# A change to a kernel

A Trainium2 kernel in raw Bass. Each change is traced through the code before it is run; then its result is given, and at the end why.

## The inputs

From the reference program:

~~~python
kernel_name = 'mk_prb_d1_jaxref_r4_0d889c'
_drawn_inputs = setup_inputs
def setup_inputs(seed: int=0):
    np.random.seed(seed)
    _w = jnp.asarray
    def _L0_attn_setup():
        import jax, jax.numpy as jnp
        import numpy as np
        B, S, E, H = (2, 512, 512, 16)
        NOPE, ROPE, VD = (128, 64, 128)
        QH = NOPE + ROPE
        LORA = 128
        ROPE_THETA = 10000.0
        EPS = 1e-06
        def _rope(xp, cos, sin):
            d2 = xp.shape[-1] // 2
            x1, x2 = (xp[..., :d2], xp[..., d2:])
            return jnp.concatenate([x1 * cos - x2 * sin, x2 * cos + x1 * sin], axis=-1)
        key = jax.random.key(seed)
        ks = jax.random.split(key, 5)
        sd = lambda n: 1.0 / np.sqrt(n)
        return {'x': jax.random.normal(ks[0], (B, S, E), jnp.float32), 'wq': jax.random.normal(ks[1], (E, H * QH), jnp.float32) * sd(E), 'wkv_a': jax.random.normal(ks[2], (E, LORA + ROPE), jnp.float32) * sd(E), 'wkv_b': jax.random.normal(ks[3], (LORA, H * (NOPE + VD)), jnp.float32) * sd(LORA), 'wo': jax.random.normal(ks[4], (H * VD, E), jnp.float32) * sd(H * VD), 'kv_norm_scale': jnp.ones((LORA,), jnp.float32)}
    _L0_attn_in = _L0_attn_setup()
    def _L0_ffn_setup():
        import math
        import jax, jax.numpy as jnp
        import numpy as np
        DIM = 512
        RANK = 8
        B, T = (4, 1024)
        def _orthogonal(key, n):
            a = jax.random.normal(key, (n, n), dtype=jnp.float32)
            q, r = jnp.linalg.qr(a)
            q = q * jnp.sign(jnp.diagonal(r))[None, :]
            return q
        key = jax.random.key(seed)
        kx, kf = jax.random.split(key)
        x = jax.random.normal(kx, (B, T, DIM), dtype=jnp.float32)
        fkeys = jax.random.split(kf, RANK)
        factors = jnp.stack([_orthogonal(fkeys[r], DIM) * (r + 1) ** (-0.5) for r in range(RANK)])
        bias = jnp.zeros((DIM,), dtype=jnp.float32)
        return {'x': x, 'factors': factors, 'bias': bias}
    _L0_ffn_in = _L0_ffn_setup()
    _d = {'L0_attn_x': _L0_attn_in['x'], 'L0_attn_wq': _L0_attn_in['wq'], 'L0_attn_wkv_a': _L0_attn_in['wkv_a'], 'L0_attn_wkv_b': _L0_attn_in['wkv_b'], 'L0_attn_wo': _L0_attn_in['wo'], 'L0_attn_kv_norm_scale': _L0_attn_in['kv_norm_scale'], 'L0_ffn_factors': _L0_ffn_in['factors'], 'L0_ffn_bias': _L0_ffn_in['bias']}
    _x0 = _d['L0_attn_x']
    _d['L0_attn_x'] = jax.random.normal(jax.random.fold_in(jax.random.key(seed), 1), (1, 2048, 512), dtype=_x0.dtype)
    del _x0
    return _d
def setup_inputs(seed=0):
    import zlib
    import numpy as np
    out = dict(_drawn_inputs(seed))
    spreads = {'L0_attn_kv_norm_scale': (1.0, 0.2), 'L0_ffn_bias': (0.0, 0.1)}
    factors = {}
    for name, (base, spread) in spreads.items():
        noise = np.random.default_rng([zlib.crc32(name.encode()), seed]).standard_normal(out[name].shape)
        drawn = base * np.exp(spread * noise) if base else spread * noise
        out[name] = jnp.asarray(drawn.astype(out[name].dtype))
    for name, factor in factors.items():
        out[name] = (out[name] * factor).astype(out[name].dtype)
    return out
~~~

## The kernel

This version passes the check below. Parts that the changes do not touch are left out, as marked.

~~~python
from contextlib import ExitStack
import numpy as np
import concourse.bass as bass
from concourse import mybir
F32, F32R = mybir.dt.float32, mybir.dt.float32r
F16, BF16 = mybir.dt.float16, mybir.dt.bfloat16
ALU = mybir.AluOpType
ACT = mybir.ActivationFunctionType
AX_X = mybir.AxisListType.X
P = 128
S, E, H = 2048, 512, 16
NOPE, ROPE, VD, LORA, RANK = 128, 64, 128, 128, 8
QH, HALF = NOPE + ROPE, ROPE // 2
CH = 512
NT, NC, KE, QT = S // P, S // CH, E // P, CH // P
SCALE = QH ** -0.5
FIRST = [sum(QT * (i + 1) for i in range(c)) for c in range(NC + 1)]
HT = FIRST[NC]
BT = 2 * HT
LAG, AHEAD = 2, 22
NB = H // 2
NEG = -1.0e30
HEADROOM = float(np.log(32.0)) / SCALE
PERIOD = {"tile": BT, "unit": 2 * NC, "head": 2}
def where(tile):
    h, s = divmod(tile, HT)
    c = max(c for c in range(NC) if FIRST[c] <= s)
    return h, c, s - FIRST[c], h * NC + c
class Silent:
    def then_inc(self, *a, **k):
        return self
    matmul = transpose = activation = tensor_copy = tensor_tensor = tensor_scalar = then_inc
    tensor_reduce = tensor_tensor_reduce = scalar_tensor_tensor = reciprocal = memset = then_inc
    bn_stats = bn_aggr = affine_select = dma_start = wait_ge = then_inc
class Counts:
    def __init__(self, sems):
        self.sems = sems
        self.at = {(part, s): {} for part in ("pre", "body", "last") for s in sems}
        self.total = {k: 0 for k in self.at}
        self.dry, self.part, self.it, self.seen, self.own = True, None, 0, {}, None
    def bias(self, s):
        return max(0, self.total["body", s] - self.total["pre", s])
    def begin(self, part, it):
        self.part, self.it, self.seen = part, it, {}
    def inc(self, ins, s, key, n=1):
        if self.dry:
            self.total[self.part, s] += n
            self.at[self.part, s][key] = self.total[self.part, s]
        ins.then_inc(self.sems[s], n)
    def wait(self, eng, s, key):
        if self.dry:
            return
        name, scope, index = key[:3]
        earlier = (name, scope, index + PERIOD[scope]) + tuple(key[3:])
        pre, body = self.total["pre", s], self.total["body", s]
        here = self.at[self.part, s]
        if self.part == "pre":
            if key not in here:
                raise KeyError((s, key))
            offset, done = self.bias(s), here[key]
        else:
            offset = self.bias(s) + pre
            if key in here:
                done = here[key]
            elif earlier in self.at["body", s]:
                done = self.at["body", s][earlier] - body
            else:
                raise KeyError((self.part, s, key))
        if self.seen.get(s, -10 ** 9) >= done:
            return
        self.seen[s] = done
        if self.part == "body":
            eng.wait_ge(self.sems[s], self.it * body + (offset + done))
            if self.own:
                eng.sem_inc(self.own, 1)
        else:
            eng.wait_ge(self.sems[s], offset + done + (body * (NB - 1) if self.part == "last" else 0))
    def wait_all(self, eng, part):
        for s in self.sems:
            n = self.bias(s) + self.total["pre", s]
            if part == "last":
                n += body_n(self, s)
            if n:
                eng.wait_ge(self.sems[s], n)
def body_n(counts, s):
    return counts.total["body", s] * (NB - 1) + counts.total["last", s]
def build(nc, x, wq, wkv_a, wkv_b, wo, kvs, factors, bias, rope_t, rope_n, out):
    ctx = ExitStack()
    with ctx:
        def sb(name, shape, dt):
            return ctx.enter_context(nc.sbuf_tensor(name, shape, dt))
# ... lines 92 to 98 left out
        vL = sb("vL", [P, NT, LORA], F16)
        acc = sb("acc", [P, NT, E], F32)
# ... lines 101 to 113 left out
        esum = sb("esum", [P, 2, CH], F32)
        oH = sb("oH", [P, CH], F32R)
        oL = sb("oL", [P, CH], F32R)
        junk = sb("junk", [P, CH], BF16)
        gmax = sb("gmax", [P, NC, QT * NC], F32)
        rmax = sb("rmax", [P, 2, QT], F32)
        rden = sb("rden", [P, QT], F32)
        ident = sb("ident", [P, P], F32)
        identr = sb("identr", [P, P], F32R)
# ... lines 123 to 129 left out
        mv = sb("mv", [P, NT, 2], F32)
        rstd = sb("rstd", [P, 2, NT], F32)
        ssq = sb("ssq", [P, 3, NT], F32)
        ps = ctx.enter_context(nc.psum_tensor("ps", [P, 8, CH], F32))
        SB, GB, OB, MB = 0, 2, 4, 6
# ... lines 135 to 146 left out
        stash = nc.dram_tensor("rope_stash", [NC, 2, P, CH], F32).ap()
# ... lines 148 to 153 left out
        sems = {n: ctx.enter_context(nc.semaphore("s_" + n)) for n in names}
        cn = Counts(sems)
        idle = {w: ctx.enter_context(nc.semaphore("idle_" + w)) for w in ("dve", "sp")}
        wait, inc = cn.wait, cn.inc
        misc = {"n": 0}
        def f(ap):
            return ap.bitcast(F32)
        def three(e, o, a, b, first=True, last=True):
            e.matmul(o, a[0], b[0], start=first, stop=False)
            e.matmul(o, a[0], b[1], start=False, stop=False)
            return e.matmul(o, a[1], b[0], start=False, stop=last)
        def bank(e, who, key, previous):
            n = misc["n"]
            misc["n"] += 1
            if who == "pe" and previous[n % 2] is not None:
                wait(e, "free", previous[n % 2])
            previous[n % 2] = key
            return ps[:, MB + n % 2, :]
        prev = {"v": [None, None]}
        def split(e, who, key, src, hi, lo):
            if who == "act":
                wait(e, "M", key)
                inc(e.activation(hi, src, ACT.Copy), "hi", key)
            if who == "dve":
                wait(e, "hi", key)
                inc(e.tensor_tensor(lo, src, f(hi), ALU.subtract), "free", key)
        def constants(e, who):
            k = ("const", "unit", 0)
            if who == "pool":
# ... lines 183 to 187 left out
                inc(e.memset(ident[:, :], 0.0), "pool", ("zero", "unit", 0))
                wait(e, "pool", ("zero", "unit", 0))
                e.affine_select(out=ident[:, :], in_=ident[:, :], compare_op=ALU.not_equal, fill=1.0,
                                base=0, pattern=[[-1, P]], channel_multiplier=1)
# ... lines 192 to 195 left out
            if who == "dve":
                e.memset(f(kR5[HALF * 2:HALF * 3, :]), 1.0)
                wait(e, "pool", k)
                e.tensor_copy(identr[:, :], ident[:, :])
                inc(e.tensor_copy(upper[:, :], umask), "free", k)
        def first_loads(e, who):
            k = ("ld", "unit", 0)
            if who == "sp":
# ... lines 204 to 207 left out
                for c in range(1, NC):
# ... lines 209 to 212 left out
                    if c == 1:
                        e.dma_start(ropen[:, :, :, :], rope_n).then_inc(sems["d_c"], 16)
                        e.dma_start(scl[:, :], kvs.rearrange("(p a) -> p a", a=1)).then_inc(sems["d_c"], 16)
                        cn_add("d_c", k, 32)
                        inc(e.dma_start(biasb, bias.rearrange("(a n) -> a n", a=1).broadcast_to([P, E])
                                        ), "d_c", k, 16)
        def cn_add(s, key, n):
            if cn.dry:
                cn.total[cn.part, s] += n
                cn.at[cn.part, s][key] = cn.total[cn.part, s]
        def split_wa(e, who):
            k = ("wa", "unit", 0)
            if who == "act":
                wait(e, "d_w", ("ld", "unit", 0))
                inc(e.activation(wa[0], wa_f, ACT.Copy), "hi", k)
            if who == "dve":
                wait(e, "hi", k)
                inc(e.tensor_tensor(wa[1], wa_f, f(wa[0]), ALU.subtract), "free", k)
        def norm_stats(e, who, c):
            ts = slice(QT * c, QT * c + QT)
            if who == "dve":
# ... lines 234 to 238 left out
                for t in range(QT * c, QT * c + QT):
                    ins = e.bn_aggr(mv[:, t, :], stats[:, t, :])
                inc(ins, "free", ("var", "unit", c))
                wait(e, "hi", ("sd", "unit", c))
                inc(e.reciprocal(rstd[:, 1, ts], rstd[:, 0, ts]), "free", ("rstd", "unit", c))
            if who == "act":
                wait(e, "pool", ("const", "unit", 0))
                wait(e, "free", ("var", "unit", c))
                inc(e.activation(rstd[:, 0, ts], mv[:, ts, 1], ACT.Sqrt, bias=eps[:, 0:1]), "hi",
                    ("sd", "unit", c))
        def transpose_x(e, who, t):
            k = ("xt", "unit", t)
            b = bank(e, who, k, prev["v"])
            xn = esum[:, t % 2, :]
            if who == "dve":
                wait(e, "free", ("rstd", "unit", t // QT))
                if t >= 2:
                    wait(e, "M", ("xt", "unit", t - 2))
                inc(e.tensor_scalar(xn, acc[:, t, :], mv[:, t, 0:1], rstd[:, 1, t:t + 1],
                                    ALU.subtract, ALU.mult), "free", ("xn", "unit", t))
            if who == "pe":
                wait(e, "pool", ("const", "unit", 0))
                wait(e, "free", ("xn", "unit", t))
                for k4 in range(KE):
                    ins = e.transpose(b[:, k4 * P:(k4 + 1) * P], xn[:, k4 * P:(k4 + 1) * P], ident[:, :])
                inc(ins, "M", k)
            if who == "pool":
                wait(e, "d_c", ("ld", "unit", 0))
                wait(e, "free", ("xn", "unit", t))
                inc(e.tensor_tensor(acc[:, t, :], acc[:, t, :], biasb, ALU.add), "pool",
                    ("bias", "unit", t))
            cols = slice(t * P, t * P + P)
            split(e, who, k, b.rearrange("p (k n) -> p k n", k=KE), xTh[:, :, cols], xTl[:, :, cols])
        def latent(e, who, p2):
            k = ("kva", "unit", p2)
            b = bank(e, who, k, prev["v"])[:, 0:2 * QH].rearrange("p (t n) -> p t n", t=2)
# ... lines 275 to 279 left out
            if who == "pe":
                wait(e, "free", ("wa", "unit", 0))
                wait(e, "free", ("xt", "unit", 2 * p2 + 1))
                for i in range(2):
                    cols = slice((2 * p2 + i) * P, (2 * p2 + i + 1) * P)
# ... lines 285 to 313 left out
                inc(e.tensor_tensor(ktmp[:, 1, :, :], lo, sin, ALU.mult), "free", k)
                wait(e, "free", k)
                e.tensor_tensor(r1, r1, ktmp[:, 0, :, :], ALU.subtract)
                inc(e.tensor_tensor(r2, r2, ktmp[:, 1, :, :], ALU.add), "free", ("rope", "unit", p2))
                wait(e, "free", ("rope", "unit", p2))
                inc(e.tensor_copy(kk[:, :, LORA + ROPE:2 * P], kk[:, :, LORA:LORA + ROPE]), "free",
                    ("kk", "unit", p2))
# ... lines 321 to 368 left out
        def split_ff(e, who):
            for k4 in range(KE):
                k = ("ff", "unit", k4)
                if who == "act":
                    wait(e, "pool", ("fac", "unit", RANK * KE - KE + k4))
                    inc(e.activation(ff[0][:, k4, :], fsum[k4], ACT.Copy), "hi", k)
                if who == "dve":
                    wait(e, "hi", k)
                    inc(e.tensor_tensor(ff[1][:, k4, :], fsum[k4], f(ff[0][:, k4, :]), ALU.subtract),
                        "free", k)
# ... lines 379 to 394 left out
        def head0():
            return cn.it * 2
        def load(e, who, kind, h, after):
            if who != "sp":
                return
# ... lines 400 to 415 left out
        def load_kv(e, who, h, first=False):
            if who == "sp":
                if first:
                    wait(e, "free", ("rope", "unit", NT // 2 - 1))
                else:
                    wait(e, "M", ("wvt", "head", h - 1))
                inc(e.dma_start(wkv[:, :], wkv_b[:, bass.ds((head0() + h) * 2 * P, 2 * P)]), "d_wkv",
                    ("wkv", "head", h), 16)
            if who == "dve":
                wait(e, "d_c", ("ld", "unit", 0)) if cn.part == "pre" else None
                wait(e, "d_wkv", ("wkv", "head", h))
                inc(e.tensor_scalar(wkv[:, :], wkv[:, :], scl[:, 0:1], None, ALU.mult), "free",
                    ("kvs", "head", h))
        def wq_transpose(e, who, h):
            k = ("tq", "head", h)
            b = bank(e, who, k, prev["v"])
            if who == "pe":
                wait(e, "d_wst", ("wq", "head", h))
                for k4 in range(KE):
                    ins = e.transpose(b[:, k4 * P:(k4 + 1) * P], wst[:, k4, :], ident[:, :])
                inc(ins, "M", k)
            if who == "act" and not (cn.part == "pre"):
                wait(e, "M", ("wvo", "head", h - 1))
            split(e, who, k, b.rearrange("p (k n) -> p k n", k=KE), wX[0][:, :, :], wX[1][:, :, :])
        def wk_transpose(e, who, h):
            k = ("tk", "head", h)
            b = bank(e, who, k, prev["v"])[:, 0:P]
            if who == "pe":
                wait(e, "free", ("kvs", "head", h))
                inc(e.transpose(b, wkv[:, 0:P], ident[:, :]), "M", k)
            split(e, who, k, b, wKT[0][:, :], wKT[1][:, :])
        def w_abs(e, who, h):
            k = ("wabs", "head", h)
            b = bank(e, who, k, prev["v"])
            if who == "pe":
                wait(e, "free", ("tq", "head", h))
                wait(e, "free", ("tk", "head", h))
                for k4 in range(KE):
                    ins = three(e, b[:, k4 * P:(k4 + 1) * P], [w[:, k4, :] for w in wX],
                                [w[:, :] for w in wKT])
                inc(ins, "M", k)
            split(e, who, k, b.rearrange("p (k n) -> p k n", k=KE), wAbs[0][:, :, :], wAbs[1][:, :, :])
        def w_pe(e, who, h):
            k = ("pew", "head", h)
            if who == "act":
                wait(e, "d_wst", ("wpe", "head", h))
                if cn.part != "pre":
                    wait(e, "M", ("pe", "unit", (h - 2) * NC + NC - 1))
                inc(e.activation(wPe[0][:, :, :], wst[:, :, :], ACT.Copy), "hi", k)
            if who == "dve":
                wait(e, "hi", k)
                inc(e.tensor_tensor(wPe[1][:, :, :], wst[:, :, :], f(wPe[0][:, :, :]), ALU.subtract),
                    "free", k)
        def wv_transpose(e, who, h):
            k = ("wvt", "head", h)
            b = bank(e, who, k, prev["v"])[:, 0:P]
            if who == "pe":
                wait(e, "free", ("kvs", "head", h))
                inc(e.transpose(b, wkv[:, P:2 * P], ident[:, :]), "M", k)
            split(e, who, k, b, wVT[0][:, :], wVT[1][:, :])
        def w_o(e, who, h):
            k = ("wos", "head", h)
            if who == "act":
                wait(e, "d_wst", ("wo", "head", h))
                wait(e, "M", ("wabs", "head", h) if cn.part == "pre" else ("wabs", "head", h))
                inc(e.activation(wX[0][:, :, :], wst[:, :, :], ACT.Copy), "hi", k)
            if who == "dve":
                wait(e, "hi", k)
                inc(e.tensor_tensor(wX[1][:, :, :], wst[:, :, :], f(wX[0][:, :, :]), ALU.subtract),
                    "free", k)
        def w_vo(e, who, h):
            k = ("wvo", "head", h)
            b = bank(e, who, k, prev["v"])
            if who == "pe":
                wait(e, "free", ("wos", "head", h))
                ins = three(e, b, [w[:, :] for w in wVT], [w[:, :, :].rearrange("p k n -> p (k n)") for w in wX])
                inc(ins, "M", k)
            split(e, who, k, b, wVo[0][:, :], wVo[1][:, :])
# ... lines 494 to 505 left out
                wait(e, "S", last_tile(u - NC))
            split(e, who, k, b, q[:, c, 0, :], q[:, c, 1, :])
        def last_tile(u):
            h, c = divmod(u, NC)
            return ("s", "tile", h * HT + FIRST[c + 1] - 1)
        def load_table(e, who, u, *after):
            if who == "sp":
                for a in after:
                    wait(e, *a)
                c = u % NC
                inc(e.dma_start(tab[:, :, :], rope_t[:, :, c * CH:(c + 1) * CH]), "d_tab",
                    ("tab", "unit", u), 16)
# ... lines 518 to 534 left out
                inc(e.tensor_tensor(sin[ROPE:P, :], b[0:ROPE, :], sin[ROPE:P, :], ALU.mult), "free", k)
# ... lines 536 to 549 left out
                    wait(e, "S", last_tile(u - NC))
                fill(e, u, [tab[:, i, :] for i in range(2)], 0)
        def fill(e, u, lohi, b):
            c = u % NC
            lo, hi = lohi
            for half in range(2):
                src = slice((2 * half + b) * HALF, (2 * half + b + 1) * HALF)
                dst = half * HALF
                e.dma_start(f(q[dst:dst + HALF, c, 2, :]), hi[src, :]).then_inc(sems[f"d_q{c}"], 16)
                e.dma_start(f(q[dst:dst + HALF, c, 3, :]), hi[src, :]).then_inc(sems[f"d_q{c}"], 16)
                cn_add(f"d_q{c}", None, 32)
                inc(e.dma_start(f(q[ROPE + dst:ROPE + dst + HALF, c, 2, :]), lo[src, :]), f"d_q{c}",
                    ("qr", "unit", u), 16)
        def q_rope_second(e, who, u):
            if who == "sp":
                wait(e, "d_stash", ("pe", "unit", u - NC))
                wait(e, "S", last_tile(u - NC))
                fill(e, u, [stash[u % NC, i] for i in range(2)], 1)
        def group(e, who, g):
            h, c, j, u = where(g)
            t, kg = divmod(j, c + 1)
# ... lines 571 to 575 left out
            if who == "pe":
                if not (cn.part == "pre" and g < 2):
                    wait(e, "max", ("g", "tile", g - 2))
                if j == 0:
                    wait(e, "free", ("q", "unit", u))
                e.matmul(b, q[:, c, 0, qs], kTh[:, ks], start=True, stop=False)
                if j == 0:
                    wait(e, f"d_q{c}", ("qr", "unit", u))
                inc(e.matmul(b, q[0:ROPE, c, 2, qs], kR4[0:ROPE, ks], start=False, stop=True), "G", k)
            if who == "dve":
                if not (cn.part == "pre" and g < 1):
                    wait(e, "max", ("g", "tile", g - 1))
                wait(e, "G", k)
                if kg < c:
# ... lines 590 to 592 left out
                        e.sem_inc(idle["dve"], 1)
                    inc(e.tensor_tensor_reduce(out=junk[:, 0:n], in0=b, in1=cmask[:, CH - n:CH], scale=1.0,
                                               scalar=NEG, op0=ALU.add, op1=ALU.max, accum_out=m), "max", k)
        def max_row(e, who, u):
            h, c = divmod(u, NC)
            k = ("mT", "unit", u)
            b = bank(e, who, k, prev["v"])[0:QT, 0:P]
            gm = gmax[:, u % NC, :].rearrange("p (t g) -> p t g", t=QT)[:, :, 0:c + 1]
            if who == "dve":
                wait(e, "max", ("g", "tile", h * HT + FIRST[c + 1] - 1))
                inc(e.tensor_reduce(rmax[:, 0, :], gm, AX_X, ALU.max), "free", ("rm", "unit", u))
                wait(e, "free", ("rm", "unit", u))
                inc(e.tensor_scalar(rmax[:, 1, :], rmax[:, 0, :], -1.0, HEADROOM, ALU.mult, ALU.add),
                    "free", ("nm", "unit", u))
                wait(e, "M", k)
                qq = q[ROPE:ROPE + QT, c, 3, :].rearrange("p (t n) -> p t n", t=QT)
                inc(e.tensor_tensor(qq, b.unsqueeze(1).broadcast_to([QT, QT, P]),
                                    ident[0:QT, 0:QT].unsqueeze(2).broadcast_to([QT, QT, P]), ALU.mult),
                    "free", k)
            if who == "pe":
                wait(e, "free", ("nm", "unit", u))
                inc(e.transpose(b, rmax[:, 1, :], ident[:, :]), "M", k)
        def scores(e, who, T):
            h, c, j, u = where(T)
            k = ("s", "tile", T)
            n0 = max(0, j - QT * c) * P
            b = ps[:, SB + T % 2, n0:CH]
            ks = slice(j * P, j * P + P)
            x2, x4 = T % 2, T % 4
            if who == "pe":
                if not (cn.part == "pre" and T < 2):
                    wait(e, "exp", ("s", "tile", T - 2))
                if j == 0:
                    wait(e, "free", ("mT", "unit", u))
                three(e, b, [kTh[:, ks], kTl[:, ks]], [q[:, c, 0, n0:], q[:, c, 1, n0:]], True, False)
                if j >= QT * c:
                    e.matmul(ps[:, SB + T % 2, n0:n0 + P], identr[:, :], upper[:, :], start=False, stop=False)
                e.matmul(b, kR4[:, ks], q[:, c, 2, n0:], start=False, stop=False)
                inc(e.matmul(b, kR5[0:ROPE + QT, ks], q[0:ROPE + QT, c, 3, n0:], start=False, stop=True),
                    "S", k)
            if who == "act":
                if not (cn.part == "pre" and T < 2):
                    wait(e, "sum", ("s", "tile", T - 2))
                    wait(e, "Pl", ("s", "tile", T - 2))
                wait(e, "S", k)
                inc(e.activation(ex[:, x2, n0:], b, ACT.Exp, scale=SCALE), "exp", k)
                if not (cn.part == "pre" and T < 4):
                    wait(e, "PV", ("s", "tile", T - 4))
                wait(e, "exp", k)
                inc(e.activation(pH[:, x4, n0:], ex[:, x2, n0:], ACT.Copy), "Ph", k)
            if who == "pool":
                wait(e, "Ph", k)
                inc(e.tensor_tensor(pL[:, x4, n0:], ex[:, x2, n0:], pH[:, x4, n0:], ALU.subtract), "Pl", k)
        def row_sum(e, who, T):
            h, c, j, u = where(T)
            n0 = max(0, j - QT * c) * P
            if who == "dve":
                k = ("s", "tile", T)
                wait(e, "exp", k)
                es = esum[:, u % 2, n0:]
                if j == 0:
                    inc(e.tensor_copy(es, ex[:, T % 2, n0:]), "sum", k)
                else:
                    wait(e, "sum", ("s", "tile", T - 1))
                    inc(e.tensor_tensor(es, es, ex[:, T % 2, n0:], ALU.add), "sum", k)
        def values(e, who, T):
            h, c, j, u = where(T)
            n0 = max(0, j - QT * c) * P
            if who == "pe":
                k = ("s", "tile", T)
                if j == 0:
                    wait(e, "free", ("o", "unit", u - 2))
                wait(e, "Pl", k)
                inc(three(e, ps[:, OB + u % 2, n0:], [vH[:, j, :], vL[:, j, :]],
                          [pH[:, T % 4, n0:], pL[:, T % 4, n0:]], j == 0, j == QT * (c + 1) - 1), "PV", k)
        def read_output(e, who, u):
            h, c = divmod(u, NC)
            k = ("o", "unit", u)
            b = ps[:, OB + u % 2, :]
            if who == "act":
                wait(e, "PV", ("s", "tile", h * HT + FIRST[c + 1] - 1))
                wait(e, "M", ("out", "unit", u - 1, QT - 1))
                inc(e.activation(oH[:, :], b, ACT.Copy), "hi", k)
            if who == "dve":
                wait(e, "hi", k)
                inc(e.tensor_tensor(oL[:, :], b, f(oH[:, :]), ALU.subtract), "free", k)
        def denominators(e, who, u):
# ... lines 680 to 683 left out
                wait(e, "sum", ("s", "tile", h * HT + FIRST[c + 1] - 1))
# ... lines 685 to 688 left out
            if who == "dve":
                wait(e, "M", k)
                wait(e, "free", ("o", "unit", u))
                inc(e.reciprocal(rden[:, :], b), "free", k)
        def head_output(e, who, u, t):
            h, c = divmod(u, NC)
            k = ("out", "unit", u, t)
# ... lines 696 to 710 left out
        def prologue():
            yield constants,
            yield first_loads,
            yield split_wa,
            for c in range(NC):
                yield norm_stats, c
                for t in range(QT * c, QT * c + QT):
                    yield transpose_x, t
                    for i in range(2 * t, 2 * t + 2):
                        yield factor, i
                for p2 in range(2 * c, 2 * c + 2):
                    yield latent, p2
                for p2 in range(2 * c, 2 * c + 2):
                    yield keys, p2
            yield split_ff,
            yield load, "q", 0, ("pool", ("bias", "unit", NT - 1))
            yield load_kv, 0, True
            for t in range(NT):
                yield ffn, t
            yield wq_transpose, 0
            yield load, "pe", 0, ("M", ("tq", "head", 0))
            yield wk_transpose, 0
            yield w_abs, 0
            yield w_pe, 0
            yield load, "o", 0, ("free", ("pew", "head", 0))
            yield load_table, 0, ("M", ("kT", "unit", NT // 2 - 1)), ("pool", ("vL", "unit", NT // 2 - 1))
            for c in range(NC):
                yield q_latent, c
                yield q_rope, c
                yield load_table, c + 1 if c < NC - 1 else 2 * NC, (f"d_q{c}", ("qr", "unit", c))
            yield w_o, 0
            yield wv_transpose, 0
            yield load, "q", 1, ("free", ("wos", "head", 0))
            yield load_kv, 1
            for g in range(AHEAD):
                yield group, g
                for u in range(2):
                    if g == FIRST[u + 1]:
                        yield max_row, u
            for T in range(LAG):
                yield scores, T
            yield row_sum, 0
        def slots(last):
            for T in range(BT):
                h, c, j, u = where(T)
                s = T % HT
                more = not last or h == 0
                yield values, T
                if not last or T + LAG < BT:
                    yield scores, T + LAG
                if not last or T + AHEAD < BT:
                    yield group, T + AHEAD
                if not last or T + 1 < BT:
                    yield row_sum, T + 1
                for uu in range(2, 2 * NC + 2):
                    hh, cc = divmod(uu, NC)
                    if hh * HT + FIRST[cc + 1] == T + AHEAD and not (last and uu >= 2 * NC):
                        yield max_row, uu
                if j == QT * (c + 1) - 1:
                    yield read_output, u
                if s == 0:
                    yield w_vo, h
                if more:
                    if s == 1:
                        yield wq_transpose, h + 1
                        if h == 1:
                            yield load, "pe", 2, ("M", ("tq", "head", 2))
                        else:
                            yield load, "o", 1, ("M", ("tq", "head", 1))
                    if s == 2:
                        yield wk_transpose, h + 1
                        yield w_abs, h + 1
                    if s == 4 and h == 1:
                        yield w_pe, 2
                        yield load, "o", 2, ("free", ("pew", "head", 2))
                    for cc, at in enumerate((6, 12, 24, 38)):
                        if s == at:
                            uu = (h + 1) * NC + cc
                            yield q_latent, uu
                            if h == 1:
                                yield q_rope, uu
                                yield load_table, uu + 1 if cc < NC - 1 else 4 * NC, \
                                    (f"d_q{cc}", ("qr", "unit", uu))
                            else:
                                yield q_rope_second, uu
                    if s == 30:
                        yield w_o, h + 1
                        yield wv_transpose, h + 1
                        if not last:
                            yield load, "q", h + 2, ("free", ("wos", "head", h + 1))
                            yield load_kv, h + 2
                if j == QT * (c + 1) - 1:
                    yield denominators, u
                    for t in range(QT):
                        yield head_output, u, t
        parts = {"pre": list(prologue()), "body": list(slots(False)), "last": list(slots(True))}
        whos = ("pe", "act", "dve", "pool", "sp")
        def run(e, who, part, it):
            cn.begin(part, it)
            misc["n"] = {"pre": 0, "body": start["body"], "last": start["last"]}[part]
            prev["v"] = {"pre": [None, None], "body": tail["body"], "last": tail["last"]}[part][:]
            for step, *args in parts[part]:
                step(e, who, *args)
        start, tail = {"body": 0, "last": 0}, {"body": [None, None], "last": [None, None]}
        for part in ("pre", "body", "last"):
            for who in whos:
                run(Silent(), who, part, 0)
            used = misc["n"]
            if part == "pre":
                start["body"] = used % 2
            if part == "body":
                assert (used - start["body"]) % 2 == 0
                start["last"] = start["body"]
                past = [(k[0], k[1], k[2] - PERIOD[k[1]]) + tuple(k[3:]) for k in prev["v"]]
                tail["body"] = tail["last"] = past
        cn.dry = False
        block = ctx.enter_context(nc.Block())
        owner = {"pe": "S G PV M", "act": "exp hi Ph", "dve": "sum max free", "pool": "Pl pool",
                 "sp": " ".join(n for n in names if n.startswith("d_"))}
        def whole(e, who):
            cn.own = idle["sp"] if who == "sp" else None
            for s in owner[who].split():
                if cn.bias(s):
                    e.sem_inc(sems[s], cn.bias(s))
            run(e, who, "pre", 0)
            cn.wait_all(e, "pre")
            with e.Fori(0, NB - 1) as it:
                run(e, who, "body", it)
            run(e, who, "last", NB - 1)
        @block.tensor
        def _(e):
            whole(e, "pe")
        @block.scalar
        def _(e):
            whole(e, "act")
        @block.vector
        def _(e):
            whole(e, "dve")
        @block.gpsimd
        def _(e):
            whole(e, "pool")
        @block.sync
        def _(e):
            whole(e, "sp")
            cn.wait_all(e, "last")
def rope_tables():
    inv = (1.0 / np.float32(10000.0) ** (np.arange(0, ROPE, 2, dtype=np.float32) / np.float32(ROPE)))
    ang = (np.arange(S, dtype=np.float32)[:, None] * inv.astype(np.float32)).astype(np.float32)
    cos, sin = np.cos(ang), np.sin(ang)
    by_row = np.empty((P, 2, S), np.float32)
    by_row[:, 0] = np.tile(cos.T, (4, 1))
    by_row[:, 1] = np.concatenate([-sin.T, -sin.T, sin.T, sin.T])
    by_pos = np.stack([cos, sin], 1).reshape(NT, P, 2, HALF).transpose(1, 0, 2, 3)
    return by_row, np.ascontiguousarray(by_pos)
def kernel(L0_attn_x, L0_attn_wq, L0_attn_wkv_a, L0_attn_wkv_b, L0_attn_wo, L0_attn_kv_norm_scale,
# ... lines 866 to 875 left out
    ins = [nc.dram_tensor(n + "_in", a.shape, F32, kind="ExternalInput").ap() for n, a in arrays.items()]
    out = nc.dram_tensor("layer_out", (S, E), F32, kind="ExternalOutput").ap()
# ... lines 878 to 881 left out
~~~

## The check

Each version is built for the chip and then run in the instruction-level simulator with its race detector on. The run must end, and the outputs must be finite and agree with the reference within bounds. A version can fail by a data race, a semaphore race, a deadlock, NaN or inf, wrong values, a read of memory that it has not written, or a refusal by the build. The simulator fills memory that was never written with NaN and refuses most reads of bytes that still belong to an earlier tile.

## Change 1, to the kernel above

~~~diff
--- before.py
+++ after.py
@@ -17,7 +17,7 @@
 FIRST = [sum(QT * (i + 1) for i in range(c)) for c in range(NC + 1)]
 HT = FIRST[NC]
 BT = 2 * HT
-LAG, AHEAD = 2, 22
+LAG, AHEAD = 3, 22
 NB = H // 2
 NEG = -1.0e30
 HEADROOM = float(np.log(32.0)) / SCALE
@@ -116,7 +116,7 @@
         oL = sb("oL", [P, CH], F32R)
         junk = sb("junk", [P, CH], BF16)
         gmax = sb("gmax", [P, NC, QT * NC], F32)
-        rmax = sb("rmax", [P, 2, QT], F32)
+        rmax = sb("rmax", [P, 2, 2, QT], F32)
         rden = sb("rden", [P, QT], F32)
         ident = sb("ident", [P, P], F32)
         identr = sb("identr", [P, P], F32R)
@@ -155,7 +155,7 @@
         cn = Counts(sems)
         idle = {w: ctx.enter_context(nc.semaphore("idle_" + w)) for w in ("dve", "sp")}
         wait, inc = cn.wait, cn.inc
-        misc = {"n": 0}
+        misc, bank_of = {"n": 0}, {}
         def f(ap):
             return ap.bitcast(F32)
         def three(e, o, a, b, first=True, last=True):
@@ -163,12 +163,14 @@
             e.matmul(o, a[0], b[1], start=False, stop=False)
             return e.matmul(o, a[1], b[0], start=False, stop=last)
         def bank(e, who, key, previous):
-            n = misc["n"]
-            misc["n"] += 1
-            if who == "pe" and previous[n % 2] is not None:
-                wait(e, "free", previous[n % 2])
-            previous[n % 2] = key
-            return ps[:, MB + n % 2, :]
+            if who == "pe":
+                n = misc["n"]
+                misc["n"] += 1
+                if previous[n % 2] is not None:
+                    wait(e, "free", previous[n % 2])
+                previous[n % 2] = key
+                bank_of[cn.part, key] = n % 2
+            return ps[:, MB + bank_of[cn.part, key], :]
         prev = {"v": [None, None]}
         def split(e, who, key, src, hi, lo):
             if who == "act":
@@ -239,23 +241,27 @@
                 for t in range(QT * c, QT * c + QT):
                     ins = e.bn_aggr(mv[:, t, :], stats[:, t, :])
                 inc(ins, "free", ("var", "unit", c))
-                wait(e, "hi", ("sd", "unit", c))
-                inc(e.reciprocal(rstd[:, 1, ts], rstd[:, 0, ts]), "free", ("rstd", "unit", c))
             if who == "act":
                 wait(e, "pool", ("const", "unit", 0))
                 wait(e, "free", ("var", "unit", c))
                 inc(e.activation(rstd[:, 0, ts], mv[:, ts, 1], ACT.Sqrt, bias=eps[:, 0:1]), "hi",
                     ("sd", "unit", c))
+        def norm_scale(e, who, c):
+            ts = slice(QT * c, QT * c + QT)
+            if who == "dve":
+                wait(e, "hi", ("sd", "unit", c))
+                inc(e.reciprocal(rstd[:, 1, ts], rstd[:, 0, ts]), "free", ("rstd", "unit", c))
+        def normalize(e, who, t):
+            if who == "dve":
+                wait(e, "free", ("rstd", "unit", t // QT))
+                if t >= 2:
+                    wait(e, "M", ("xt", "unit", t - 2))
+                inc(e.tensor_scalar(esum[:, t % 2, :], acc[:, t, :], mv[:, t, 0:1], rstd[:, 1, t:t + 1],
+                                    ALU.subtract, ALU.mult), "free", ("xn", "unit", t))
         def transpose_x(e, who, t):
             k = ("xt", "unit", t)
             b = bank(e, who, k, prev["v"])
             xn = esum[:, t % 2, :]
-            if who == "dve":
-                wait(e, "free", ("rstd", "unit", t // QT))
-                if t >= 2:
-                    wait(e, "M", ("xt", "unit", t - 2))
-                inc(e.tensor_scalar(xn, acc[:, t, :], mv[:, t, 0:1], rstd[:, 1, t:t + 1],
-                                    ALU.subtract, ALU.mult), "free", ("xn", "unit", t))
             if who == "pe":
                 wait(e, "pool", ("const", "unit", 0))
                 wait(e, "free", ("xn", "unit", t))
@@ -421,8 +427,10 @@
                     wait(e, "M", ("wvt", "head", h - 1))
                 inc(e.dma_start(wkv[:, :], wkv_b[:, bass.ds((head0() + h) * 2 * P, 2 * P)]), "d_wkv",
                     ("wkv", "head", h), 16)
-            if who == "dve":
-                wait(e, "d_c", ("ld", "unit", 0)) if cn.part == "pre" else None
+        def scale_kv(e, who, h):
+            if who == "dve":
+                if cn.part == "pre":
+                    wait(e, "d_c", ("ld", "unit", 0))
                 wait(e, "d_wkv", ("wkv", "head", h))
                 inc(e.tensor_scalar(wkv[:, :], wkv[:, :], scl[:, 0:1], None, ALU.mult), "free",
                     ("kvs", "head", h))
@@ -593,17 +601,20 @@
                         e.sem_inc(idle["dve"], 1)
                     inc(e.tensor_tensor_reduce(out=junk[:, 0:n], in0=b, in1=cmask[:, CH - n:CH], scale=1.0,
                                                scalar=NEG, op0=ALU.add, op1=ALU.max, accum_out=m), "max", k)
+        def max_column(e, who, u):
+            h, c = divmod(u, NC)
+            gm = gmax[:, u % NC, :].rearrange("p (t g) -> p t g", t=QT)[:, :, 0:c + 1]
+            if who == "dve":
+                wait(e, "max", ("g", "tile", h * HT + FIRST[c + 1] - 1))
+                inc(e.tensor_reduce(rmax[:, u % 2, 0, :], gm, AX_X, ALU.max), "free", ("rm", "unit", u))
+                wait(e, "free", ("rm", "unit", u))
+                inc(e.tensor_scalar(rmax[:, u % 2, 1, :], rmax[:, u % 2, 0, :], -1.0, HEADROOM, ALU.mult, ALU.add),
+                    "free", ("nm", "unit", u))
         def max_row(e, who, u):
             h, c = divmod(u, NC)
             k = ("mT", "unit", u)
             b = bank(e, who, k, prev["v"])[0:QT, 0:P]
-            gm = gmax[:, u % NC, :].rearrange("p (t g) -> p t g", t=QT)[:, :, 0:c + 1]
-            if who == "dve":
-                wait(e, "max", ("g", "tile", h * HT + FIRST[c + 1] - 1))
-                inc(e.tensor_reduce(rmax[:, 0, :], gm, AX_X, ALU.max), "free", ("rm", "unit", u))
-                wait(e, "free", ("rm", "unit", u))
-                inc(e.tensor_scalar(rmax[:, 1, :], rmax[:, 0, :], -1.0, HEADROOM, ALU.mult, ALU.add),
-                    "free", ("nm", "unit", u))
+            if who == "dve":
                 wait(e, "M", k)
                 qq = q[ROPE:ROPE + QT, c, 3, :].rearrange("p (t n) -> p t n", t=QT)
                 inc(e.tensor_tensor(qq, b.unsqueeze(1).broadcast_to([QT, QT, P]),
@@ -611,7 +622,7 @@
                     "free", k)
             if who == "pe":
                 wait(e, "free", ("nm", "unit", u))
-                inc(e.transpose(b, rmax[:, 1, :], ident[:, :]), "M", k)
+                inc(e.transpose(b, rmax[:, u % 2, 1, :], ident[:, :]), "M", k)
         def scores(e, who, T):
             h, c, j, u = where(T)
             k = ("s", "tile", T)
@@ -712,116 +723,168 @@
             yield constants,
             yield first_loads,
             yield split_wa,
-            for c in range(NC):
-                yield norm_stats, c
-                for t in range(QT * c, QT * c + QT):
+            yield norm_stats, 0
+            yield norm_scale, 0
+            yield normalize, 0
+            facs = iter(range(RANK * KE))
+            for t in range(NT + 4):
+                if t < NT:
+                    if t % QT == 1 and t // QT + 1 < NC:
+                        yield norm_stats, t // QT + 1
+                    if t % QT == 3 and t // QT + 1 < NC:
+                        yield norm_scale, t // QT + 1
+                    if t + 1 < NT:
+                        yield normalize, t + 1
                     yield transpose_x, t
-                    for i in range(2 * t, 2 * t + 2):
+                    for _, i in zip(range(3), facs):
                         yield factor, i
-                for p2 in range(2 * c, 2 * c + 2):
-                    yield latent, p2
-                for p2 in range(2 * c, 2 * c + 2):
-                    yield keys, p2
-            yield split_ff,
+                if t % 2 == 1 and 3 <= t:
+                    if t // 2 - 1 < NT // 2:
+                        yield "pe act", latent, t // 2 - 1
+                    if t == 3:
+                        continue
+                if t % 2 == 0 and t >= 4:
+                    if t // 2 - 2 < NT // 2:
+                        yield "dve", latent, t // 2 - 2
+                        yield keys, t // 2 - 2
             yield load, "q", 0, ("pool", ("bias", "unit", NT - 1))
             yield load_kv, 0, True
-            for t in range(NT):
-                yield ffn, t
+            yield load_table, 0, ("M", ("kT", "unit", NT // 2 - 1)), ("pool", ("vL", "unit", NT // 2 - 1))
+            yield split_ff,
+            yield scale_kv, 0
             yield wq_transpose, 0
             yield load, "pe", 0, ("M", ("tq", "head", 0))
             yield wk_transpose, 0
+            yield ffn, 0
             yield w_abs, 0
+            yield ffn, 1
             yield w_pe, 0
             yield load, "o", 0, ("free", ("pew", "head", 0))
-            yield load_table, 0, ("M", ("kT", "unit", NT // 2 - 1)), ("pool", ("vL", "unit", NT // 2 - 1))
             for c in range(NC):
-                yield q_latent, c
                 yield q_rope, c
                 yield load_table, c + 1 if c < NC - 1 else 2 * NC, (f"d_q{c}", ("qr", "unit", c))
-            yield w_o, 0
-            yield wv_transpose, 0
-            yield load, "q", 1, ("free", ("wos", "head", 0))
-            yield load_kv, 1
-            for g in range(AHEAD):
+                yield q_latent, c
+                if c == 0:
+                    for t in range(2, 9):
+                        yield ffn, t
+                    yield w_o, 0
+                if c == 1:
+                    for t in range(9, NT):
+                        yield ffn, t
+                    yield wv_transpose, 0
+                    yield load, "q", 1, ("free", ("wos", "head", 0))
+                    yield load_kv, 1
+                if c == 2:
+                    for g in range(FIRST[2]):
+                        yield group, g
+                    for u in range(2):
+                        yield max_column, u
+            for g in range(FIRST[2], AHEAD):
                 yield group, g
-                for u in range(2):
-                    if g == FIRST[u + 1]:
+                if g == FIRST[2] + 1:
+                    for u in range(2):
                         yield max_row, u
             for T in range(LAG):
                 yield scores, T
-            yield row_sum, 0
+                if T:
+                    yield row_sum, T - 1
         def slots(last):
+            late = []
+            def task(step, *args):
+                if sum(isinstance(x[0], str) for x in late) >= 2:
+                    yield from late
+                    late.clear()
+                late.append(("act dve pool sp", step, *args))
+                yield ("pe", step, *args)
             for T in range(BT):
                 h, c, j, u = where(T)
                 s = T % HT
                 more = not last or h == 0
+                yield from late
+                late.clear()
                 yield values, T
                 if not last or T + LAG < BT:
                     yield scores, T + LAG
                 if not last or T + AHEAD < BT:
                     yield group, T + AHEAD
-                if not last or T + 1 < BT:
-                    yield row_sum, T + 1
+                if not last or T + LAG - 1 < BT:
+                    yield row_sum, T + LAG - 1
                 for uu in range(2, 2 * NC + 2):
                     hh, cc = divmod(uu, NC)
-                    if hh * HT + FIRST[cc + 1] == T + AHEAD and not (last and uu >= 2 * NC):
-                        yield max_row, uu
+                    if not (last and uu >= 2 * NC):
+                        if hh * HT + FIRST[cc + 1] == T + AHEAD:
+                            yield max_column, uu
+                        if hh * HT + FIRST[cc + 1] == T + AHEAD - 1:
+                            yield from task(max_row, uu)
                 if j == QT * (c + 1) - 1:
                     yield read_output, u
-                if s == 0:
-                    yield w_vo, h
+                if T >= QT:
+                    before = where(T - 1)[3] if j == 0 else where(T - j - 1)[3] if j < QT else None
+                    if j == 0:
+                        yield from task(denominators, before)
+                    if 1 <= j <= 2:
+                        for t in range(2 * j - 2, 2 * j):
+                            yield from task(head_output, before, t)
+                if s == 3:
+                    yield from task(w_vo, h)
                 if more:
-                    if s == 1:
-                        yield wq_transpose, h + 1
+                    if s == 4:
+                        yield scale_kv, h + 1
+                        yield from task(wq_transpose, h + 1)
                         if h == 1:
                             yield load, "pe", 2, ("M", ("tq", "head", 2))
                         else:
                             yield load, "o", 1, ("M", ("tq", "head", 1))
-                    if s == 2:
-                        yield wk_transpose, h + 1
-                        yield w_abs, h + 1
-                    if s == 4 and h == 1:
+                    if s == 5:
+                        yield from task(wk_transpose, h + 1)
+                    if s == 7:
+                        yield from task(w_abs, h + 1)
+                    if s == 7 and h == 1:
                         yield w_pe, 2
                         yield load, "o", 2, ("free", ("pew", "head", 2))
-                    for cc, at in enumerate((6, 12, 24, 38)):
+                    for cc, (at, at_rope) in enumerate(((9, 11), (14, 16), (24, 26), (37, 34))):
+                        uu = (h + 1) * NC + cc
+                        if s == at_rope and h == 1:
+                            yield from task(q_rope, uu)
+                            late.append((load_table, uu + 1 if cc < NC - 1 else 4 * NC,
+                                         (f"d_q{cc}", ("qr", "unit", uu))))
                         if s == at:
-                            uu = (h + 1) * NC + cc
-                            yield q_latent, uu
-                            if h == 1:
-                                yield q_rope, uu
-                                yield load_table, uu + 1 if cc < NC - 1 else 4 * NC, \
-                                    (f"d_q{cc}", ("qr", "unit", uu))
-                            else:
+                            yield from task(q_latent, uu)
+                            if h == 0:
                                 yield q_rope_second, uu
                     if s == 30:
                         yield w_o, h + 1
-                        yield wv_transpose, h + 1
+                        yield from task(wv_transpose, h + 1)
                         if not last:
                             yield load, "q", h + 2, ("free", ("wos", "head", h + 1))
                             yield load_kv, h + 2
-                if j == QT * (c + 1) - 1:
-                    yield denominators, u
-                    for t in range(QT):
-                        yield head_output, u, t
-        parts = {"pre": list(prologue()), "body": list(slots(False)), "last": list(slots(True))}
+            yield from late
+            yield denominators, u
+            for t in range(QT):
+                yield head_output, u, t
         whos = ("pe", "act", "dve", "pool", "sp")
+        parts = {"pre": prologue(), "body": slots(False), "last": slots(True)}
+        parts = {part: [(x[0].split(), *x[1:]) if isinstance(x[0], str) else (whos, *x) for x in steps]
+                 for part, steps in parts.items()}
         def run(e, who, part, it):
             cn.begin(part, it)
             misc["n"] = {"pre": 0, "body": start["body"], "last": start["last"]}[part]
             prev["v"] = {"pre": [None, None], "body": tail["body"], "last": tail["last"]}[part][:]
-            for step, *args in parts[part]:
-                step(e, who, *args)
+            for whom, step, *args in parts[part]:
+                if who in whom:
+                    step(e, who, *args)
         start, tail = {"body": 0, "last": 0}, {"body": [None, None], "last": [None, None]}
         for part in ("pre", "body", "last"):
             for who in whos:
                 run(Silent(), who, part, 0)
-            used = misc["n"]
+                if who == "pe":
+                    used, users = misc["n"], prev["v"]
             if part == "pre":
                 start["body"] = used % 2
             if part == "body":
                 assert (used - start["body"]) % 2 == 0
                 start["last"] = start["body"]
-                past = [(k[0], k[1], k[2] - PERIOD[k[1]]) + tuple(k[3:]) for k in prev["v"]]
+                past = [(k[0], k[1], k[2] - PERIOD[k[1]]) + tuple(k[3:]) for k in users]
                 tail["body"] = tail["last"] = past
         cn.dry = False
         block = ctx.enter_context(nc.Block())
~~~

### Trace

1. Hunks in order.
 - `LAG` 2→3: score lead, banks SB+T%2, `ex` (2 slots), `pH`/`pL` (4 slots), `esum`.
 - `rmax` gains a u%2 axis (32 B more per partition).
 - `bank`: only PE numbers banks 6/7; others look up `bank_of`.
 - `norm_stats` gives its reciprocal to `norm_scale`, and `transpose_x` its `tensor_scalar` to `normalize`; xn in `esum[t%2]`.
 - `load_kv` gives its DVE half to `scale_kv`.
 - `max_row` gives its reduction to `max_column`.
 - Prologue: `latent` split by engine, `ffn` spread, `load_table` 0 earlier, `q_rope` before `q_latent`, groups earlier.
 - Slots: `late`/`task` delay non-PE halves; denominators and outputs move into the next unit.
 - `run` filters by engine; parity comes from the PE pass.

2. Score lead. Does depth 3 overrun two banks? Slot T issues `scores` T+3; PE waits exp(T+1), the last reader of bank SB+(T+3)%2. ACT writes `ex[(T+3)%2]` after sum(T+1) and Pl(T+1). `row_sum, T + LAG - 1` puts sum T+1 in slot T-1. `pH[(T+3)%4]` waits PV(T-1), issued by PE in slot T-1. In the prologue, scores 2 needs sum 0, and `row_sum, 0` follows scores 1. No cycle, and each reuse has its wait.

3. Counts across the loop. Body tiles are 3..82 for scores and 2..81 for sums. Slot 0 asks exp 1, found as `earlier` key 81; values 0..2 ask Pl 80..82; PV -1 maps to 79. At iteration 0 such a wait is at most bias+pre, already guaranteed by `wait_all(e, "pre")`.

4. `bank_of`. Could a reader look up a missing or stale bank? `whos` begins with "pe", and each part's dry run does PE first, so every key exists before ACT or DVE asks. The body makes the same bank users as before: 8 max_row, 2 each of w_vo, wq, wk, w_abs and wv, 8 q_latent, 4 q_rope, 8 denominators, 32 outputs. The parity assert is unaffected. The last two users are out(7,2) and out(7,3), moved back to unit -1 by `past`, and the final steps run undelayed.

5. Can `task` deadlock? PE's bank user n waits for free of n-2. `task` flushes when two delayed string entries are held, so the non-PE half of n-2 is emitted before user n's. Slot 5: out 0 and out 1 are held; wk_transpose makes a third, so both flush first. Slot 4: denominators and wq_transpose, two held. A delayed `load_table` is not counted, but it uses no bank. The cycle does not form.

6. max halves. FIRST = 0,4,12,24,40. For u=2, `max_column` is at T=2 (24=2+22) and `max_row` at T=3; for u=9, T=70 and 71. Is `rmax[u%2,1]` overwritten while PE transposes it? DVE's `max_row` u waits M mT(u), and is queued before `max_column` u+2, at least four slots on. In the prologue both columns use different slots, and u=2 comes in the body. The q row written by `max_row` was last read by scores of u-4, long issued on PE before this transpose's M.

7. `esum` reuse. `row_sum` with j=0 has no wait of its own for PE's denominator read of unit u-2. Denominators(u) start at slot start(u+1), and their DVE half, with `wait(e, "M", k)`, is flushed one slot later. The first sum of u+2 is at start(u+2)-2, at least start(u+1)+2 because the shortest unit has 4 tiles. At the seam, sum 80 writes slot 0, last used by unit 6; its denominators were at T=64. DVE has therefore passed that M wait first.

8. Weights. `w_vo` waits only for wos, yet reads wVT, finished after wos. In the body wv_transpose is at s=30; max_row (T=31 or 71) and then q_latent (s=37) for h=0 or q_rope (s=34) for h=1 take the next banks, and the second bank user after wvt waits free(wvt). In the prologue many bank users follow. wVo: outputs of unit 3 sit in slots 41–42, w_vo 1 in 43; ACT's wVo write waits M wvo, after those matmuls, since the Trainium skill's TensorE page says MATMULs complete in program order. In the last part with h=1, w_vo takes n, denominators n+1 (if they use one bank), out 0 n+2, which waits free(wvo).

9. `wX`: wq_transpose on ACT waits M wvo(h), issued a slot earlier; `w_o` at s=30 waits M wabs. `w_pe` precedes w_abs's delayed half on ACT, but needs only wst and M pe(3), satisfied by the earlier iteration's q_rope 11. `load "o" 2` waits free pew 2. Nothing circular appears.

10. `wkv`. load_kv 1 in the prologue is scaled only at s=4 of the body: key wkv 1 maps to 3. Head 2 is loaded at T=30 and scaled at T=44, before wk_transpose 2 at T=45. `load_kv` waits M wvt(h-1), so it does not overwrite a live half.

11. `q`. q_latent at 9, 14, 24, 37 waits S of the old unit's last tile (3, 11, 23, 39), scored in slots 0, 8, 20, 36. First new groups are in slots 18, 22, 30, 42. q_rope at s=34 leads by three, so its fill waits S 79 until slot 76; only SP is known to stall, and that unit's groups come in the next iteration.

12. Prologue. `normalize` t+1 waits M xt(t-1), the last reader of that `esum` half; `norm_scale` c+1 at t%4==3 precedes normalize of its first tile. Latent p2 on PE is at t=2p2+3, its DVE half at t=2p2+4 just before keys p2: p2=7 at 17 and 18, inside range(20). For p2 up to 5, transpose_x takes one bank after latent, and keys would wait on kva, already emitted.

13. Outputs. read_output u on ACT waits M out(u-1,3), issued at j=2 while read_output is at j=3 or later. T<4 skips the predecessor because each body drains unit 7 itself; T=40 takes unit 3. `rden` is rewritten only after the previous outputs were flushed.

14. Left out: buffer aliases in lines 135–146, and constants, denominators, factor, ffn, first_loads, group in part, head_output, kernel, keys, latent, load, norm_stats in part, q_latent and q_rope in part. Whether the earlier `load_table` or spread `ffn` meets an alias cannot be told.

15. No printed line yields a fault. The riskiest new access is the later denominator read of `esum`, closed by DVE's `wait(e, "M", k)` ahead of the next overwrite. The forecast is a pass, with doubt left for the unseen latent, alias and ffn lines.

Verdict before the run: it passes the check (chance of passing: 76 in 100).

### Result

The version passed the check.

## Why change 1 passed

A near version failed with a data race:

~~~text
RaceCondition: Single-core race (core 0)
WRITE(rmax) without proper synchronization with prior op READ(rmax) which is DVE instruction #229, but this WRITE is only synchronized with DVE instructions through #228.
Prior Instruction I-5952 : DVE TensorScalarPtr wait:S[s_free]>=120 out=[dt.float32@rmax_set+4:[[8, 128], [1, 4]]] in=[dt.float32@rmax_set:[[8, 128], [1, 4]], -1, 48.02264535411775] op0=AluOpType.mult reverse0=False op1=AluOpType.add reverse1=False apply_transpose=False is_tensor_scalar_addr=False is_scalar_tensor_tensor=False is_tensor_tensor_scan=False negate_second_output=False  update:S[s_free]++1
[cut]
~~~

From that version to this one (the hunks that bear on the fault; 10 others are left out):

~~~diff
--- before.py
+++ after.py
@@ -117,5 +117,5 @@
         junk = sb("junk", [P, CH], BF16)
         gmax = sb("gmax", [P, NC, QT * NC], F32)
-        rmax = sb("rmax", [P, 2, QT], F32)
+        rmax = sb("rmax", [P, 2, 2, QT], F32)
         rden = sb("rden", [P, QT], F32)
         ident = sb("ident", [P, P], F32)
@@ -605,7 +607,7 @@
             if who == "dve":
                 wait(e, "max", ("g", "tile", h * HT + FIRST[c + 1] - 1))
-                inc(e.tensor_reduce(rmax[:, 0, :], gm, AX_X, ALU.max), "free", ("rm", "unit", u))
+                inc(e.tensor_reduce(rmax[:, u % 2, 0, :], gm, AX_X, ALU.max), "free", ("rm", "unit", u))
                 wait(e, "free", ("rm", "unit", u))
-                inc(e.tensor_scalar(rmax[:, 1, :], rmax[:, 0, :], -1.0, HEADROOM, ALU.mult, ALU.add),
+                inc(e.tensor_scalar(rmax[:, u % 2, 1, :], rmax[:, u % 2, 0, :], -1.0, HEADROOM, ALU.mult, ALU.add),
                     "free", ("nm", "unit", u))
         def max_row(e, who, u):
@@ -621,5 +623,5 @@
             if who == "pe":
                 wait(e, "free", ("nm", "unit", u))
-                inc(e.transpose(b, rmax[:, 1, :], ident[:, :]), "M", k)
+                inc(e.transpose(b, rmax[:, u % 2, 1, :], ident[:, :]), "M", k)
         def scores(e, who, T):
             h, c, j, u = where(T)
~~~

The easiest place to break is the prologue, where `for u in range(2): yield max_column, u` puts two reductions back to back on DVE before either `max_row`. Within one column, `wait(e, "free", ("rm", "unit", u))` orders the reduce before the scalar op, but nothing makes the next column's reduce wait for that scalar op's `nm` increment.

The near version had one `rmax` of `[P, 2, QT]`. Its message names as prior op a `TensorScalarPtr` (#229) reading `rmax_set` and writing `rmax_set+4`, and a WRITE ordered only through #228. The writer is not printed; likely it is the reduce of `max_column` 1 after the scalar op of `max_column` 0. By the code, that version also let the second column's scalar op overwrite `rmax[:, 1, :]` before PE transposed unit 0 (not run).

This version writes `rmax[:, u % 2, 0, :]` and transposes `rmax[:, u % 2, 1, :]`. A half is reused at u+2, after DVE has passed `wait(e, "M", k)` in `max_row` u; PE's transpose behind that count had waited for `nm` u. The deciding rule is the checker's, from the message: a same-engine overwrite on DVE needs a wait or an explicit drain that covers the earlier read.

On a chip. No chip run of this version is shown, and a pass in the simulator leaves that open.

The trace in hindsight. The forecast was right. Step 6 decided it: "both columns use different slots" covers the prologue, and the M wait covers reuse at u+2. It asked about PE's transpose and did not spell out the scalar op's own read of the reduce result, which the near version's message names. Step 15 put the greatest risk on `esum`; the near run fell on `rmax`.



Steps 4, 7, 8, 12 and 13 rest partly on left-out bodies of `denominators`, `head_output`, `q_rope`, `factor`, `latent` and `keys`. The pass settles, for the simulator, step 14's doubts about aliases met by the earlier `load_table` and the spread `ffn`.

To carry over. When a change splits a step so that its first half runs for two units in a row, check each scratch buffer between the halves: the second unit's write needs its own slot or a wait covering the first unit's last read, and on the same engine too a wait or an explicit drain.
